# A change to a kernel

A Trainium2 kernel in raw Bass. Each change is traced through the code before it is run; then its result is given, and at the end why.

## The inputs

The reference program's inputs, by name, type and shape:

~~~text
x: float32 [4, 512, 256]
ctx_1024: float32 [4, 1601, 256]
L0_attn_Wq: float32 [256, 1024]
L0_attn_Wk: float32 [256, 1024]
L0_attn_Wv: float32 [256, 1024]
L0_attn_Wo: float32 [1024, 256]
L0_attn_bo: float32 [256]
L0_attn_rel_pos_bias: float32 [16, 256]
L0_xattn_Wq: float32 [256, 256]
L0_xattn_bq: float32 [256]
L0_xattn_Wkv: float32 [512, 256]
L0_xattn_bkv: float32 [512]
L0_xattn_q_gamma: float32 [16]
L0_xattn_k_gamma: float32 [16]
L0_ffn_classifier_weight: float32 [40, 256]
L0_ffn_e_score_correction_bias: float32 [40]
L0_ffn_gate_up_proj: float32 [40, 256, 256]
L0_ffn_down_proj: float32 [32, 256, 128]
~~~

## The kernel

This version passes the check below. Parts that the changes do not touch are left out, as marked.

~~~python
import math
from collections import namedtuple
from contextlib import ExitStack
import concourse.bass as bass
from concourse import mybir
F32 = mybir.dt.float32
F32R = mybir.dt.float32r
I32 = mybir.dt.int32
ALU = mybir.AluOpType
ACT = mybir.ActivationFunctionType
AX = mybir.AxisListType
P = 128
B, T, D = 4, 512, 256
KD = D // P
TT = T // P
H = 16
DH = 64
# ... lines 18 to 23 left out
E_ROUTED, E_ALL, TOP_K, INTER = 32, 40, 6, 128
ROUTE_SCALE = 2.5
TILES = B * TT
LN_EPS = 1e-5
RMS_EPS = 1.1920928955078125e-07
RSQRT_MAGIC = 0x5F3759DF
REGION = B * T
# ... lines 31 to 40 stand in the diff
class Chain:
    def __init__(self, eng, sem):
        self.eng, self.sem, self.n = eng, sem, 0
    def then_wait(self, ins):
        self.n += 1
        ins.then_inc(self.sem, 1)
        self.eng.wait_ge(self.sem, self.n)
def rsqrt(dve, chain, out, x, tmp, done=None):
# ... lines 49 to 51 left out
        chain.then_wait(dve.scalar_tensor_tensor(out=tmp, in0=out, scalar=-0.5, in1=out,
                                                 op0=ALU.mult, op1=ALU.mult))
        chain.then_wait(dve.tensor_tensor(tmp, tmp, x, ALU.mult))
        last = dve.scalar_tensor_tensor(out=out, in0=tmp, scalar=1.5, in1=out,
                                        op0=ALU.add, op1=ALU.mult)
# ... lines 57 to 60 left out
def layernorm(dve, chain, out, x, tiles, stats, mean_var, var, rstd, tmp, done=None):
    for t in range(tiles):
        last = dve.bn_stats(stats[:, t, :], x[:, t, :])
    chain.then_wait(last)
    for t in range(tiles):
        last = dve.bn_aggr(mean_var[:, t, :], stats[:, t, :])
# ... lines 67 to 69 left out
    for t in range(tiles):
        last = dve.tensor_scalar(out[:, t, :], x[:, t, :], mean_var[:, t, 0:1], rstd[:, t:t + 1],
                                 ALU.subtract, ALU.mult)
# ... lines 73 to 79 stand in the diff
    SLOTS = 6
    SCORES = 3
    OUTS = PAIRS + 2
    BIAS_W = T + P
    NORM_X_AT = 12
    LOAD_X_AT = 15
    ADD_BO_AT = 20
    LOAD_XN_AT = 27
    LOADS_AT = STEPS * B - 5
    HALVES_AT = STEPS * B + 3
    NORM_AT = STEPS * B + 5
    FIRST = 26 - STEPS
    LAST = STEPS * B + LOAD_X_AT + 1
    CLEARED = E_ROUTED * B * T // P // (STEPS * B)
# ... lines 94 to 113 left out
    with ExitStack() as ctx:
        def sb(name, shape, dt=F32):
            return ctx.enter_context(nc.sbuf_tensor("sa_" + name, shape, dt))
        def bank(name):
            return ctx.enter_context(nc.psum_tensor("sa_" + name, [P, 512], F32))
        def sem(name):
            return held.enter_context(nc.semaphore("sa_" + name))
# ... lines 121 to 123 left out
        wo_sb = sb("wo", [P, PAIRS, D])
        bo_row = sb("bo", [P, D])
# ... lines 126 to 144 left out
        sums = sb("sums", [P, 2 * STEPS])
        recip = sb("recip", [P, 2 * STEPS])
        blank = sb("blank", [P, ROW])
# ... lines 148 to 183 left out
        filled = sem("filled")
# ... lines 185 to 187 left out
        def wait_out(eng, f):
            if act_out[f]:
                eng.wait_ge(fill_out_act, act_out[f])
            if dve_out[f]:
                eng.wait_ge(fill_out, dve_out[f])
# ... lines 193 to 198 left out
        def pt_blocks(h, r):
            at = pt_at(h, 0, r)
# ... lines 201 to 204 left out
        def value_step(s):
            pair, at = divmod(s - LAG_PV - (TT - 1), TT)
            return (pair, at) if 0 <= pair < PAIRS * B and at in (0, 2) else None
        def run_sync(sp, first_loads):
            sp.dma_start(xn[:], x[0].rearrange("(t p) d -> p t d", p=P)).then_inc(xn_in, 16)
            sp.dma_start(ext[:, P:P + BIAS_LEN], bias_rev).then_inc(bias_in, 16)
            for n, (r, w) in enumerate(zip(raw, (wq, wk, wv))):
                sp.dma_start(r.rearrange("p (c n) -> p c n", c=KD),
                             w.rearrange("(c p) n -> p c n", p=P)).then_inc(w_in[n], 16)
                if n == 0:
                    sp.wait_ge(ext_done, 2)
                    sp.dma_start(ext_scratch, ext).then_inc(ext_out, 16)
            sp.wait_ge(ext_out, 16)
            def load_toeplitz(p):
                sp.dma_start(toeplitz[:, 2 * p:2 * p + 2, :],
                             bass.AP(ext_scratch.tensor, 2 * p * BIAS_W + 1,
                                     [[1, P], [BIAS_W, 2], [1, T]])).then_inc(toep_in[p], 16)
            load_toeplitz(0)
            sp.dma_start(x_sb[:], x[0].rearrange("(t p) d -> p t d", p=P)).then_inc(x_in, 16)
            sp.dma_start(bo_row[:], bo.partition_broadcast(P)).then_inc(bo_in, 16)
            def clear_rows(first, blocks):
                sp.dma_start(rows[1 + first * P:1 + (first + blocks) * P, :]
                             .rearrange("(n p) w -> p n w", p=P),
                             blank[:].unsqueeze(1).to_broadcast([P, blocks, ROW])).then_inc(filled, 16)
            for s in range(FIRST, LAST):
                b, i = divmod(s, STEPS)
                if 0 <= s < STEPS * B:
                    if s == 0:
# ... lines 233 to 243 stand in the diff
                    clear_rows(CLEARED * STEPS * B, 1)
                    for p in range(1, PAIRS):
                        load_toeplitz(p)
                    sp.dma_start(wo_sb[:], wo.rearrange("(c p) n -> p c n", p=P)).then_inc(wo_in, 16)
# ... lines 248 to 253 left out
                if i == LOAD_X_AT and b >= 1:
                    sp.wait_ge(fill_out, dve_out[fill_at["y", b - 1, TT - 1]])
                    sp.dma_start(x1[b - 1].rearrange("(t p) d -> p t d", p=P), x_sb[:]
                                 ).then_inc(x1_out, 16)
                    if b < B:
# ... lines 259 to 265 stand in the diff
            pool.affine_select(out=ident[:], in_=ident[:], compare_op=ALU.not_equal, fill=1.0,
                               base=0, pattern=[[-1, P]], channel_multiplier=1
                               ).then_inc(ident_ready, 1)
            pool.memset(blank[:], 0.0).then_inc(blank_ready, 1)
            pool.wait_ge(bo_in, 16)
            for s in range(STEPS * B):
                b, i = divmod(s, STEPS)
                for t in (2 * s, 2 * s + 1):
                    h, r, w = tile_of(t)
                    col = t % (2 * STEPS)
# ... lines 276 to 278 left out
                if i == ADD_BO_AT:
                    pool.wait_ge(x_in, 16 * (b + 1))
                    pool.tensor_tensor(x_sb[:], x_sb[:], bo_row[:].unsqueeze(1)
                                       .to_broadcast([P, TT, D]), ALU.add).then_inc(x_bo_ready, 1)
        def run_tensor(pe):
            def product(out, parts, chunks):
# ... lines 285 to 291 left out
            def fill(this):
# ... lines 293 to 309 left out
                elif kind == "v":
                    half, t = divmod(i, TT)
# ... lines 312 to 324 left out
            def scores(s):
# ... lines 326 to 332 left out
                for n, (u, v) in enumerate(((q_hi, k_hi), (q_hi, k_lo), (q_lo, k_hi))):
                    for a in range(2):
                        rows = slice(a * DH, (a + 1) * DH)
# ... lines 336 to 376 left out
        def run_scalar(act):
            def high(this):
# ... lines 379 to 386 left out
                elif kind == "v":
                    half, t = divmod(i, TT)
# ... lines 389 to 395 left out
            def exps(t):
# ... lines 397 to 399 left out
                act.activation(probs[:, t % SLOTS, 0:w], probs[:, t % SLOTS, 0:w], ACT.Exp,
                               bias=neg_max[:, i:i + 1], scale=-1.0,
                               accum_out=sums[:, i:i + 1]).then_inc(exp_ready, 1)
# ... lines 403 to 422 left out
        def run_vector(dve, first_halves, first_norm):
            chain = Chain(dve, dve_chain)
            def low(this):
# ... lines 426 to 437 left out
                if kind == "xt":
                    dve.tensor_tensor(xt_lo[:, i, :], pf[f % 2][:], xt_hi[:, i, :].bitcast(F32),
                                      ALU.subtract).then_inc(fill_out, 1)
                    return
                hi, lo = ((q_hi, q_lo), (k_hi, k_lo))[kind == "k"]
                dve.tensor_tensor(lo[pair % 2][:], pf[f % 2][:], hi[pair % 2][:].bitcast(F32),
                                  ALU.subtract).then_inc(fill_out, 1)
# ... lines 445 to 490 left out
            for n, (r, hi, lo) in enumerate(zip(raw, w_hi, w_lo)):
# ... lines 492 to 495 left out
                dve.tensor_tensor(lo[:].rearrange("p c n -> p (c n)"), r,
                                  hi[:].rearrange("p c n -> p (c n)").bitcast(F32),
                                  ALU.subtract).then_inc(w_ready, 1)
            for s in range(FIRST + 1, LAST):
# ... lines 500 to 510 left out
                if 0 <= s < STEPS * B:
                    dve.wait_ge(exp_ready, 2 * s + 2)
                    dve.reciprocal(recip[:, 2 * i:2 * i + 2], sums[:, 2 * i:2 * i + 2]
# ... lines 514 to 528 left out
        def weights_used(eng):
            eng.wait_ge(fill_psum, fill_at["k", B - 1, PAIRS - 1] + 1)
        def finished(eng):
# ... lines 532 to 538 stand in the diff
def cross_attention(nc, held, finished, psum_left, x1, ctx_t, wq_t, bq, wkv_t, bkv, q_gamma, k_gamma, x2, cls_t, score_bias, rows,
                    picked, sent):
    SAFE = 40.0
    ROWS = 2 * XD
# ... lines 543 to 547 left out
    LAG_PV = 2
    RING = 6
    TURNED = 3
    Q_RING = 6
# ... lines 552 to 562 stand in the diff
    CUTS = -(-KT // 2)
    CUT_AT = {4: 2, 6: 3, 12: 4, 17: 5, 21: 6}
# ... lines 565 to 569 left out
    CUT_Q_AT = [16, 29]
    LOAD_AT = {5: 4, 7: 5, 13: 6}
    LOAD_NEXT_AT = {18: 0, 22: 1, 32: 2, 34: 3}
    LOAD_X_AT = 15
    STORE_AT = 6
    NORM_X_AT = 44
# ... lines 576 to 582 stand in the diff
    ROUTE_CONSTS_AT = (B - 2, 36)
# ... lines 584 to 590 stand in the diff
    SENDS_IN_16 = 24
    WEIGHTS_AT = (B - 1, 21)
# ... lines 593 to 597 left out
    def quad(j):
        b, r = divmod(j, SLOTS)
# ... lines 600 to 602 left out
    def step_of(b, s):
        if (b, s) in ROUTE:
            return ROUTE[b, s]
# ... lines 606 to 612 left out
    act_out, dve_out, prepared, before = {}, {}, {}, {}
# ... lines 614 to 635 left out
    with ExitStack() as ctx:
        def sb(name, shape, dt=F32):
            return ctx.enter_context(nc.sbuf_tensor("xa_" + name, shape, dt))
        def sem(name):
            return held.enter_context(nc.semaphore("xa_" + name))
# ... lines 641 to 648 left out
        wq_sb = sb("wq", [P, KD, D])
# ... lines 650 to 703 left out
        at = ROUTED * TT * ROW
# ... lines 705 to 770 left out
        def wait_out(eng, f):
            if act_out[f]:
                eng.wait_ge(prep_out_act, act_out[f])
            if dve_out[f]:
                eng.wait_ge(prep_out, dve_out[f])
# ... lines 776 to 794 left out
        def run_sync(sp, first_weights):
# ... lines 796 to 799 left out
            for b in range(-1, B + 1):
                nb = b + 1
                for s in slots_of(b):
# ... lines 803 to 819 left out
                    if (b, s) in ROUTE_LOAD_AT:
# ... lines 821 to 828 left out
                        sp.dma_start(xr[r], x2[r].rearrange("(t p) d -> p t d", p=P)).then_inc(xr_in[r], 16)
# ... lines 830 to 832 left out
                    if (b, s) in ROUTE_STORE_AT:
                        r = ROUTE_STORE_AT[b, s]
                        sp.wait_ge(xr_done, r + 1)
                        sp.dma_start(x2[r].rearrange("(t p) d -> p t d", p=P), xr[r]).then_inc(xr_out, 16)
        def run_gpsimd(pool, more_consts):
            chain = Chain(pool, pool_chain)
            def cut(batch, g):
                i, n, count = (CUTS * batch + g) % 2, cut_size(g), CUTS * batch + g
                pool.wait_ge(ctx_in[i], 16 * (count // 2 + 1))
                before_b, before_g = divmod(count - 2, CUTS)
                pool.wait_ge(prep_psum, fill_of(before_b, "kv", min(2 * before_g + 1, KT - 1)) + 1)
# ... lines 844 to 854 left out
            def norm_k(batch, c):
# ... lines 856 to 858 left out
                pool.tensor_tensor(heads, heads, rms[g][0:m, i * H:(i + 1) * H].unsqueeze(2)
                                   .to_broadcast([m, H, XD]), ALU.mult).then_inc(kn_ready, 1)
                pool.wait_ge(kn_ready, batch * KT + c + 1)
            def split_k(batch, c):
                m, g, i = rows_of(c), c // 4, c % 4
                slot = (batch * KT + c) % TURNED
                if c >= TURNED:
                    pool.wait_ge(prep_psum, fill_of(batch, "kt", c - TURNED) + 1)
# ... lines 867 to 886 left out
            def numbered(dst, pattern, base, channel):
                n = math.prod(count for _, count in pattern)
                chain.then_wait(pool.iota(numbers[:, 0:n], pattern=pattern, base=base,
                                          channel_multiplier=channel))
                made = numbers[:, 0:n]
                if len(pattern) == 2:
                    made = made.rearrange("p (a b) -> p a b", b=pattern[1][1])
                chain.then_wait(pool.tensor_copy(dst, made))
# ... lines 895 to 979 left out
        def run_tensor(pe):
            def keys_values(batch, c, bank):
                m, count, i = rows_of(c), CUTS * batch + c // 2, c % 2
# ... lines 983 to 1016 left out
            def turn_q(batch, n, bank):
                half, g, part = n // 4, n // 2 % 2, (q_hi, q_lo)[n % 2]
# ... lines 1019 to 1080 left out
            def scores(j, shifted):
# ... lines 1082 to 1085 left out
                parts = [q_aug[0][:, (4 * b + g) % Q_RING, :], q_aug[1][:, (4 * b + g) % Q_RING, :]]
                if shifted:
                    parts.append(q_shift[:, g, :])
                for k, q in enumerate(parts):
                    for i in range(4):
                        rows = slice(ROWS * i, ROWS * (i + 1))
# ... lines 1092 to 1112 left out
            def largest(b):
                if b >= 1:
                    pe.wait_ge(probs_ready, 2 * SLOTS * b)
                for n in range(2 * H * TT):
                    h, t, half = n // (2 * TT), n // 2 % TT, n % 2
                    count = 2 * H * TT * b + n
                    if count >= 2:
                        pe.wait_ge(max_ready, count - 1)
                    rows = slice(ROWS * (h % 4), ROWS * (h % 4 + 1))
                    for i in range(2):
                        at = SPAN_AT[2 * half + i]
# ... lines 1124 to 1164 left out
        def run_scalar(act):
# ... lines 1166 to 1196 left out
            def high_first(s):
# ... lines 1198 to 1226 left out
                if s in CUT_Q_AT:
                    half, n = CUT_Q_AT.index(s), TT * H // 2
# ... lines 1229 to 1254 left out
        def first_halves(dve):
# ... lines 1256 to 1258 left out
            for g in range(2):
                dve.wait_ge(ct0_hi_done, g + 1)
                dve.tensor_tensor(ct_lo[g][:], raw[g][:], ct_hi[g][:].bitcast(F32),
                                  ALU.subtract).then_inc(ct_ready, 1)
# ... lines 1263 to 1274 left out
        def run_vector(dve):
# ... lines 1276 to 1316 left out
            def pick(r, logits):
                chain.then_wait(dve.tensor_reduce(tmp[:], logits, AX.X, ALU.max))
                chain.then_wait(dve.tensor_tensor(picks, logits, tmp[:].unsqueeze(2).to_broadcast([P, TT, E_ALL]),
                                                  ALU.subtract))
                dve.memset(choice[:, :, E_ALL:], HUGE).then_inc(prep_out, 1)
                first = counted[r % 2][:, 0:E_ALL]
                if r == 0:
                    last = dve.memset(first.bitcast(F32), 0.0)
                else:
                    last = dve.tensor_copy(first, counted[1 - r % 2][:, TT * E_ALL:].bitcast(F32))
                last.then_inc(shifted, 1)
            def choose(r):
# ... lines 1329 to 1331 left out
                chain.then_wait(dve.tensor_tensor(picks, picks, rstd[:].unsqueeze(2).to_broadcast([P, TT, E_ALL]),
                                                  ALU.mult))
                dve.wait_ge(router_in, 32)
                chain.then_wait(dve.tensor_tensor(choice[:, :, 0:E_ALL], picks, bias_row.unsqueeze(1)
# ... lines 1336 to 1449 left out
            def shift(b):
                for n in range(2 * H * TT):
                    h, t, half = n // (2 * TT), n // 2 % TT, n % 2
# ... lines 1453 to 1466 left out
            def low_first(s):
# ... lines 1468 to 1482 left out
                if s in CUT_Q_AT:
                    half, n = CUT_Q_AT.index(s), TT * H // 2
                    dve.wait_ge(q0_hi_done, half + 1)
# ... lines 1486 to 1492 left out
            for b in range(-1, B + 1):
# ... lines 1494 to 1499 left out
                for s in slots_of(b):
# ... lines 1501 to 1523 left out
                    if s == NORM_Q_AT:
                        chain.then_wait(dve.tensor_tensor(
                            q_heads, q_heads, rms_q[:].unsqueeze(2).to_broadcast([P, TT * H, XD]),
                            ALU.mult))
                    if s == GAIN_Q_AT:
                        dve.tensor_tensor(q_heads, q_heads, gain[:].unsqueeze(1)
                                          .to_broadcast([P, TT * H, XD]), ALU.mult
# ... lines 1531 to 1533 left out
        def through(eng):
            eng.wait_ge(x2_part, QUADS * B)
        def stored(eng):
            eng.wait_ge(xr_out, 16 * ROUTED)
        def sent_ready(eng):
# ... lines 1539 to 1545 stand in the diff
    FAR = 1.0e6
    TO_TILES = 1.5 * 2 ** 23 * P
    ZEROS = 16
    X_RING = 6
    T_RING = 3
    H_RING = 3
# ... lines 1552 to 1558 stand in the diff
    ALONE = 12
    TOKENS_AT = {48: 0, 56: 1, 64: 2}
    FIRST_WEIGHTS = 22
# ... lines 1562 to 1574 stand in the diff
        def skip(name, n=None):
            sb("skip_" + name, [P, (SKIPS[name] if n is None else n) // 4])
        def sem(name):
            return held.enter_context(nc.semaphore("mo_" + name))
# ... lines 1579 to 1584 left out
        numbers = sb("numbers", [P, E_ROUTED * TILES], I32)
# ... lines 1586 to 1589 left out
        spare_at = sb("spare_at", [P, N_TILES])
        is_late = sb("is_late", [P, 1])
# ... lines 1592 to 1598 stand in the diff
        xt = sb("xt", [P, KD, T])
        same = sb("same", [P, TT, TOP_K, E_ALL])
        choice = sb("choice", [P, TT, E_ALL + SENTINELS])
# ... lines 1602 to 1629 left out
        found = sb("found", [P, 2])
        at_e = sb("at_e", [P, 2])
# ... lines 1632 to 1638 stand in the diff
        dest = sb("dest", [P, N_TILES], I32)
        skip("end_rows", 64)
        w_all = sb("w_all", [P, E_ROUTED * (KD * 2 * INTER + D)])
        DOWN_AT = E_ROUTED * KD * 2 * INTER
        acc = sb("acc", [P, TT * LAST, D])
# ... lines 1644 to 1647 left out
        y = [sb(f"y{i}", [P, D]) for i in range(Y_RING)]
        hit = sb("hit", [P, 2, TOP_K])
        hits = sb("hits", [P, 2, 2, TOP_K])
# ... lines 1651 to 1657 stand in the diff
        dve_chain = sem("dve_chain")
        early_psum = sem("early_psum")
# ... lines 1660 to 1680 left out
        gu_ready = sem("gu_ready")
        y_psum = sem("y_psum")
# ... lines 1683 to 1689 stand in the diff
        def tokens(c):
# ... lines 1691 to 1699 stand in the diff
            at, n = lo * KD * 2 * INTER, (hi - lo) * KD * 2 * INTER
            sp.dma_start(w_all[:, at:at + n], gate_up_p[:, at:at + n]).then_inc(w_in, 16)
# ... lines 1702 to 1714 stand in the diff
            kept.through(sp)
            load_weights(sp, FIRST_WEIGHTS, E_ROUTED)
            for i in range(2):
                at = i * E_ROUTED // 2 * D
                sp.dma_start(w_all[:, DOWN_AT + at:DOWN_AT + at + E_ROUTED // 2 * D],
                             down_p[:, at:at + E_ROUTED // 2 * D]).then_inc(w_in, 16)
            kept.stored(sp)
            sp.wait_ge(sent[0], 16 * SENT_BEFORE)
            sp.wait_ge(steer_ready, 1)
            for t in range(N_TILES):
                if t == EARLY:
                    sp.wait_ge(sent[1], 16 * TT * TOP_K)
                if t in TOKENS_AT:
# ... lines 1728 to 1761 stand in the diff
                sp.dma_start(out_v[:, CHUNK * c:CHUNK * (c + 1), :],
                             tokens(c).rearrange("p (t d) -> p t d", d=D)).then_inc(out_done, 16)
            sp.wait_ge(out_done, 16 * TILES // CHUNK)
        def more_consts(pool):
            chain = Chain(pool, pool_chain)
            def numbered(dst, pattern, base, channel):
                n = math.prod(count for _, count in pattern)
                chain.then_wait(pool.iota(numbers[:, 0:n], pattern=pattern, base=base,
                                          channel_multiplier=channel))
                made = numbers[:, 0:n]
                if len(pattern) == 2:
                    made = made.rearrange("p (a b) -> p a b", b=pattern[1][1])
                chain.then_wait(pool.tensor_copy(dst, made))
# ... lines 1775 to 1782 left out
            chain.then_wait(pool.tensor_copy(earlier_r[:], earlier[:]))
            chain.then_wait(pool.memset(region_at[:, E_ROUTED:], FAR))
# ... lines 1785 to 1794 stand in the diff
            pool.memset(caps[:, 1:2], float(E_ROUTED - 1))
            pool.memset(first_row[:, 1:2], 0.0)
            pool.nop().then_inc(const_ready, 1)
        def early_tiles(pool):
            chain = Chain(pool, early_ready)
            late = is_late[:].to_broadcast([P, E_ROUTED])
# ... lines 1801 to 1805 left out
            pool.tensor_copy(counted[:, 0, :], picked[:].bitcast(F32))
# ... lines 1807 to 1810 left out
            chain.then_wait(pool.tensor_scalar(filled_n, counts[:], TO_TILES, 1.0 / P, ALU.subtract, ALU.mult))
            held = early_n[2]
            for i in range(5):
                at = ZEROS - 2 ** i
                chain.then_wait(pool.tensor_tensor(early_n[i % 2][:, ZEROS:], held[:, ZEROS:],
                                                   held[:, at:at + E_ROUTED], ALU.add))
                held = early_n[i % 2]
            filled = held[:, ZEROS:]
            chain.then_wait(pool.tensor_scalar(taken[:], filled, float(EARLY), None, ALU.min))
            chain.then_wait(pool.tensor_tensor(swap[:], taken[:], filled, ALU.add))
            chain.then_wait(pool.tensor_scalar(swap[:], swap[:], -1.0, float(EARLY), ALU.mult, ALU.add))
            chain.then_wait(pool.tensor_tensor(swap[:], swap[:], late, ALU.mult))
            chain.then_wait(pool.tensor_tensor(early_ends[:], swap[:], filled, ALU.add))
            chain.then_wait(pool.tensor_copy(swap[:], filled_n))
            chain.then_wait(pool.tensor_tensor(swap[:, 0:E_ROUTED - 1], swap[:, 0:E_ROUTED - 1], taken[:, 1:], ALU.add))
            chain.then_wait(pool.tensor_tensor(swap[:, 0:E_ROUTED - 1], swap[:, 0:E_ROUTED - 1],
                                               taken[:, 0:E_ROUTED - 1], ALU.subtract))
            chain.then_wait(pool.tensor_tensor(swap[:], swap[:], late, ALU.mult))
            chain.then_wait(pool.tensor_tensor(swap[:], swap[:], filled_n, ALU.subtract))
# ... lines 1830 to 1832 left out
            chain.then_wait(pool.tensor_tensor(first_row[:, 0:1], first_row[:, 0:1], tile_no[:], ALU.add))
            chain.then_wait(pool.tensor_scalar(first_row[:, 0:1], first_row[:, 0:1], float(P), 1.0,
# ... lines 1835 to 1854 stand in the diff
            assert early_tiles(pool) == EARLY_STEPS
            pool.wait_ge(row_ready, 1)
            for n in range(TT * TOP_K):
                t, k = divmod(n, TOP_K)
                pool.indirect_dma_start(
                    out=rows, out_offset=bass.IndirectOffsetOnAxis(ap=place_i[:, t, k:k + 1], axis=0),
                    in_=packed[:, t, :], in_offset=None).then_inc(sent[1], 16)
# ... lines 1862 to 1864 left out
            for tile in range(2 * (TT * TOP_K - ALONE), N_TILES):
                send_tile(pool, tile)
        def run_tensor(pe):
# ... lines 1868 to 1871 left out
            kept.sent_ready(pe)
            pe.matmul(banks[:, 2, 0:E_ROUTED], ones_r[:], picked[:, 0:E_ROUTED], start=True, stop=True
                      ).then_inc(early_psum, 1)
            pe.wait_ge(kept.router_in, 32)
# ... lines 1876 to 1919 left out
            def front(t):
# ... lines 1921 to 1924 left out
                for half in range(2):
                    for c in range(KD):
                        at = c * 2 * INTER + half * INTER
# ... lines 1928 to 1996 left out
        def run_vector(dve):
# ... lines 1998 to 2016 left out
            chain.then_wait(dve.tensor_tensor(scores[:], logits, class_mean[:], ALU.subtract))
            chain.then_wait(dve.tensor_reduce(row_max[:], scores[:], AX.X, ALU.max))
            chain.then_wait(dve.tensor_tensor(scores[:], scores[:], row_max[:].unsqueeze(2)
# ... lines 2020 to 2023 left out
            dve.wait_ge(kept.router_in, 32)
# ... lines 2025 to 2028 left out
            chain.then_wait(dve.tensor_tensor(scores[:], scores[:], row_rec[:].unsqueeze(2)
                                              .to_broadcast([P, TT, E_ALL]), ALU.mult))
            chain.then_wait(dve.tensor_tensor(choice[:, :, 0:E_ALL], scores[:], kept.bias_row.unsqueeze(1)
# ... lines 2032 to 2051 left out
            chain.then_wait(dve.tensor_scalar(n_tiles, ends[:], TO_TILES, 1.0 / P, ALU.subtract, ALU.mult))
            held = all_n[2]
            for i in range(5):
                at = ZEROS - 2 ** i
                chain.then_wait(dve.tensor_tensor(all_n[i % 2][:, ZEROS:], held[:, ZEROS:],
                                                  held[:, at:at + E_ROUTED], ALU.add))
                held = all_n[i % 2]
# ... lines 2059 to 2069 left out
            dve.tensor_tensor(diag[:], ident[:].unsqueeze(1).to_broadcast([P, 2, P]),
                              at_e[:].unsqueeze(2).to_broadcast([P, 2, P]), ALU.mult).then_inc(diag_ready, 1)
# ... lines 2072 to 2075 left out
            dve.tensor_copy(steer[:], banks[0:1, 5, 0:2 * N_TILES]).then_inc(steer_ready, 1)
            chain.then_wait(dve.tensor_scalar(row_no[:], banks[:, 5, 0:N_TILES], tile_no[:], None, ALU.add))
# ... lines 2078 to 2081 left out
            chain.then_wait(dve.tensor_tensor(place[:], ranks, region_at[:].unsqueeze(1)
                                              .to_broadcast([P, TT, E_ALL]), ALU.add))
# ... lines 2084 to 2087 left out
            chain.then_wait(dve.tensor_tensor(
                same[:], place[:].unsqueeze(2).to_broadcast([P, TT, TOP_K, E_ALL]),
                six[:, :, 0:TOP_K].unsqueeze(3).to_broadcast([P, TT, TOP_K, E_ALL]), ALU.is_equal))
            chain.then_wait(dve.tensor_tensor(
                same[:], same[:], weights[:].unsqueeze(2).to_broadcast([P, TT, TOP_K, E_ALL]), ALU.mult))
            chain.then_wait(dve.tensor_tensor(meta[:, :, 0, :], six[:, :, 0:TOP_K], trash_at[:], ALU.min))
            dve.tensor_copy(place_i[:], meta[:, :, 0, :])
            dve.tensor_reduce(meta[:, :, 1, :], same[:], AX.X, ALU.add).then_inc(row_ready, 1)
            def owned(t):
# ... lines 2097 to 2106 stand in the diff
                chain.then_wait(dve.tensor_tensor(
                    hits[:], xs[:, i:i + 2, D + TOP_K:].rearrange("p t (a k) -> p t a k", k=TOP_K),
                    hit[:].unsqueeze(2).to_broadcast([P, 2, 2, TOP_K]), ALU.mult))
                chain.then_wait(dve.tensor_reduce(own[:, t:t + 2, :], hits[:], AX.X, ALU.add))
                dve.tensor_tensor(dest[:, t:t + 2], own[:, t:t + 2, 1], spare_at[:, t:t + 2], ALU.max
                                  ).then_inc(own_ready, 2)
            def gate(t):
                dve.wait_ge(silu_ready, t + 1)
                if t >= H_RING:
# ... lines 2116 to 2151 stand in the diff
    ext_scratch = nc.dram_tensor("extended_bias", (H, T + P), F32).ap()
# ... lines 2153 to 2174 stand in the diff
                own.sync(sp, first_loads)
                cross.sync(sp, first_weights)
                mixed.sync(sp)
            @block.gpsimd
            def _(pool):
                own.gpsimd(pool)
                cross.gpsimd(pool, more_consts)
                mixed.gpsimd(pool)
            @block.tensor
            def _(pe):
                own.tensor(pe)
                cross.tensor(pe)
                mixed.tensor(pe)
            @block.scalar
            def _(act):
                own.scalar(act)
                cross.scalar(act)
                mixed.scalar(act)
            @block.vector
            def _(dve):
                own.vector(dve, first_halves, first_norm)
                cross.vector(dve)
                mixed.vector(dve)
# ... lines 2198 to 2233 left out
~~~

## The check

Each version is built for the chip and then run in the instruction-level simulator with its race detector on. The run must end, and the outputs must be finite and agree with the reference within bounds. A version can fail by a data race, a semaphore race, a deadlock, NaN or inf, wrong values, a read of memory that it has not written, or a refusal by the build. The simulator fills memory that was never written with NaN and refuses most reads of bytes that still belong to an earlier tile. The race detector takes semaphore waits and drains, with what follows from them, as order. Queue order serves between TensorE's matmuls and transposes, except in the row-tile case below; on another engine it does not order a compute instruction's write after an earlier compute instruction's read, whatever the distance. It also counts as data races, when nothing orders them, two engines on one PSUM bank and 32-partition quadrant, reads included; two matmuls from different row tiles of one tiling mode into one bank and quadrant; and two Pool instructions in which different Q7 cores both read or both write the same 16 partitions, the cores being counted from each operand's start partition. A wait on an engine's compute instruction covers its earlier compute instructions. Most reads of SBUF or PSUM bytes last written under another tensor's name are refused, padding included.

## Change 1, to the kernel above

~~~diff
--- before.py
+++ after.py
@@ -31,10 +31,7 @@
 N_TILES = TILES * TOP_K + E_ROUTED
 IDLE = 1 + E_ROUTED * REGION
 TRASH = IDLE + P
-LANES = 3
-PLAIN = 80
-SPARE = P
-SLOT_ROWS = PLAIN * P
+SLOT_ROWS = N_TILES * P
 ROW = D + 3 * TOP_K
 Programs = namedtuple("Programs", "sync gpsimd tensor scalar vector")
 Kept = namedtuple("Kept", "x_sb cls bias_row router_in through stored sent_ready")
@@ -73,7 +70,7 @@
         if done is not None and t % TT == TT - 1:
             last.then_inc(done, 1)
     return last
-def self_attention(nc, held, x, wq, wk, wv, wo, bo, bias_rev, ext_scratch, x1, rows, parts, slots):
+def self_attention(nc, held, x, wq, wk, wv, wo, bo, bias_rev, ext_scratch, x1, rows, slots):
     STEPS = PAIRS * TT
     LAG_T = 2
     LAG_PV = 4
@@ -233,11 +230,8 @@
                         sp.wait_ge(blank_ready, 1)
                     sp.wait_ge(s_psum, 2 * s + 1)
                     clear_rows(CLEARED * s, CLEARED)
-                    if s < LANES * (1 + TILES):
-                        lane, n = divmod(s, 1 + TILES)
-                        sp.dma_start(parts[lane][n * P:(n + 1) * P, :], blank[:, 0:D]).then_inc(filled, 16)
-                    elif s < LANES * (1 + TILES) + TOP_K * TILES // 2:
-                        n = SLOT_ROWS + 2 * P * (s - LANES * (1 + TILES))
+                    if s < TOP_K * TILES // 2:
+                        n = SLOT_ROWS + 2 * P * s
                         sp.dma_start(slots[n:n + 2 * P, :].rearrange("(n p) d -> p n d", p=P),
                                      blank[:, 0:D].unsqueeze(1).to_broadcast([P, 2, D])).then_inc(filled, 16)
                 if s == 0:
@@ -259,7 +253,7 @@
                         sp.wait_ge(x1_out, 16 * b)
                         sp.dma_start(x_sb[:], x[b].rearrange("(t p) d -> p t d", p=P)).then_inc(x_in, 16)
             sp.wait_ge(x1_out, 16 * B)
-            sp.wait_ge(filled, 16 * (STEPS * B + 1 + LANES * (1 + TILES) + TOP_K * TILES // 2))
+            sp.wait_ge(filled, 16 * (STEPS * B + 1 + TOP_K * TILES // 2))
         def run_gpsimd(pool):
             pool.memset(ident[:], 0.0).then_inc(zeroed, 1)
             pool.wait_ge(zeroed, 1)
@@ -532,7 +526,7 @@
             eng.wait_ge(fill_psum, len(what))
             eng.wait_ge(fill_out, dve_out[-1])
             eng.wait_ge(x1_out, 16 * B)
-            eng.wait_ge(filled, 16 * (STEPS * B + 1 + LANES * (1 + TILES)))
+            eng.wait_ge(filled, 16 * (STEPS * B + 1 + TOP_K * TILES // 2))
         def psum_left(eng):
             eng.wait_ge(fill_out, dve_out[-1])
         return Programs(run_sync, run_gpsimd, run_tensor, run_scalar, run_vector), weights_used, finished, psum_left
@@ -552,11 +546,11 @@
     SPAN = 402
     SPAN_AT = [0, 400, 800, M_KEYS - SPAN]
     PLAN = [("kv", 0), ("kv", 1), ("kv", 2), ("kv", 3), ("o", 0), ("x", 0), ("x", 1), ("kv", 4),
-            ("q", 0), ("q", 1), ("kv", 5), None, ("kv", 6), ("kt", 0), ("kt", 1), ("kv", 7),
+            ("q", 0), ("q", 1), ("kv", 5), ("kv", 6), ("kv", 7), ("kt", 0), ("kt", 1), None,
             ("kt", 2), ("o", 0), ("kv", 8), ("kt", 3), ("kv", 9), ("kv", 10), ("kv", 11), ("kv", 12),
-            ("qt", 0), ("qt", 1), ("qt", 2), ("qt", 3), ("kt", 4), ("kt", 5), ("o", 0), ("kt", 6),
+            ("qt", 0), ("qt", 1), ("qt", 2), ("qt", 3), None, ("kt", 4), ("o", 0), ("kt", 5), ("kt", 6),
             ("kt", 7), ("kt", 8), ("kt", 9), ("kt", 10), ("kt", 11), ("kt", 12), ("qt", 4), ("qt", 5),
-            ("qt", 6), ("qt", 7), None, ("o", 0), None, None, None, None, None, None, None, None]
+            None, ("qt", 6), ("o", 0), None, None, None, ("qt", 7), None, None, None, None]
     RMS_AT = [4, 16, 23, 26]
     NORM_K_AT = [7, 8, 9, 10, 19, 20, 21, 22, 26, 27, 28, 29, 30]
     SPLIT_AFTER = 3
@@ -576,7 +570,7 @@
     O_AT = 4
     PRO_BANKS = [6, 7, 0, 1, 2, 3, 4, 5]
     ROUTED = B - 1
-    ROUTE = {(B - 2, 42): ("rx", 0, 0), (B - 2, 44): ("rx", 0, 1), (B - 2, 45): ("rl", 0, 0),
+    ROUTE = {(B - 2, 44): ("rx", 0, 0), (B - 2, 45): ("rx", 0, 1), (B - 2, 46): ("rl", 0, 0),
              (B - 2, 51): ("rk", 0, 0), (B - 1, 6): ("rx", 1, 0), (B - 1, 7): ("rx", 1, 1),
              (B - 1, 10): ("rl", 1, 0), (B - 1, 19): ("rk", 1, 0), (B - 1, 22): ("rx", 2, 0),
              (B - 1, 23): ("rx", 2, 1), (B - 1, 26): ("rl", 2, 0), (B - 1, 32): ("rk", 2, 0)}
@@ -584,7 +578,7 @@
     ROUTE_LOADS_AT = (B - 2, 30)
     ROUTE_LOAD_AT = {(B - 2, 30): 0, (B - 2, 32): 1, (B - 1, 16): 2}
     ROUTE_NORM_AT = {(B - 2, 38): 0, (B - 1, 1): 1, (B - 1, 17): 2}
-    ROUTE_EXP_AT = {(B - 2, 48): 0, (B - 1, 12): 1, (B - 1, 28): 2}
+    ROUTE_EXP_AT = {(B - 2, 49): 0, (B - 1, 12): 1, (B - 1, 28): 2}
     ROUTE_STORE_AT = {(B - 1, 5): 0, (B - 1, 20): 1, (B - 1, 36): 2}
     SEND_FROM = 2
     SEND_LAG = 3
@@ -1539,7 +1533,7 @@
             eng.wait_ge(row_ready, ROUTED)
         return (Programs(run_sync, run_gpsimd, run_tensor, run_scalar, run_vector), first_loads, first_halves,
                 first_norm, Kept(x_sb, cls, bias_row, router_in, through, stored, sent_ready))
-def experts(nc, held, kept, sent, x2, gate_up_p, down_p, rows, parts, slots, picked, out):
+def experts(nc, held, kept, sent, x2, gate_up_p, down_p, rows, slots, picked, out):
     SENTINELS = 2
     LAST = B - 1
     HUGE = 3.0e38
@@ -1552,7 +1546,7 @@
     W_RING = 3
     Y_RING = 16
     SCATTERS = 8
-    SUM_LOADS = TILES // 2
+    SUMMED = [n // 3 for n in range(7 * 3)] + [7, 7, 8]
     EARLY = 40
     AHEAD = 2
     SENT_BEFORE = LAST * TT * TOP_K
@@ -1562,13 +1556,6 @@
     EARLY_STEPS = 24
     SKIPS = {"x": 4096, "to_send": 4608 + 288 + 14 * D * 4 - TILES * D * 4}
     CHUNK = 2
-    SLOT_RING = 4
-    SLOT_LOADS = [(c, k) for c in range(TILES // CHUNK) for k in range(0, TOP_K, 2)]
-    SLOTS_FROM = PLAIN + 12
-    SLOT_LOAD_AT = [SLOTS_FROM + 7 * n // 5 for n in range(len(SLOT_LOADS))]
-    SLOT_ADD_AT = [t - 2 for t in SLOT_LOAD_AT]
-    LAST_TILES = range(N_TILES - LANES, N_TILES)
-    SLOT_LOADS_EACH = len(SLOT_LOADS) // SLOT_RING
     with ExitStack() as ctx:
         def sb(name, shape, dt=F32):
             return ctx.enter_context(nc.sbuf_tensor("mo_" + name, shape, dt))
@@ -1592,7 +1579,6 @@
         late_rows = sb("late_rows", [P, 1])
         caps = sb("caps", [P, 2])
         first_row = sb("first_row", [P, 2])
-        slot_base = sb("slot_base", [P, TOP_K])
         skip("end_consts", 2400)
         skip("x")
         packed = sb("packed", [P, TT, ROW])
@@ -1632,7 +1618,7 @@
         diag = sb("diag", [P, 2, P])
         row_no = sb("row_no", [P, N_TILES])
         steer = sb("steer", [1, 2 * N_TILES], I32)
-        slot_part = sb("slot_part", [P, SLOT_RING, 2, CHUNK * D])
+        skip("sums", TILES * D * 4)
         skip("to_send")
         xs = sb("xs", [P, X_RING, ROW])
         own = sb("own", [P, N_TILES, 2])
@@ -1651,7 +1637,6 @@
         own_x = kept.x_sb
         banks = ctx.enter_context(nc.psum_tensor("mo_banks", [P, 8, 512], F32))
         acc_in = sem("acc_in")
-        slot_added = sem("slot_added")
         w_in = sem("w_in")
         const_ready = sem("const_ready")
         pool_chain = sem("pool_chain")
@@ -1683,7 +1668,7 @@
         own_ready = sem("own_ready")
         y_ready = sem("y_ready")
         y_sent = [sem(f"y_sent{i}") for i in range(SCATTERS)]
-        parts_in = [sem(f"parts_in{i}") for i in range(SUM_LOADS)]
+        parts_in = [sem(f"parts_in{i}") for i in range(SUMMED[-1] + 1)]
         out_ready = sem("out_ready")
         out_done = sem("out_done")
         meta = packed[:, :, D:].rearrange("p t (a k) -> p t a k", k=TOP_K)
@@ -1691,9 +1676,12 @@
             t = CHUNK * c
             chunk = own_x[:, t - TT * LAST:t - TT * LAST + CHUNK, :] if t >= TT * LAST else acc[:, t:t + CHUNK, :]
             return chunk.rearrange("p t d -> p (t d)")
-        def part(c, lane, n=1):
-            at = lane * TILES * D + c * CHUNK * D
-            return w_all[:, at:at + n * CHUNK * D]
+        def pick(b, k):
+            at = (b * TOP_K + k) * TT * D
+            return w_all[:, at:at + TT * D]
+        def pick_landed(eng, b, k):
+            i = SUMMED[b * TOP_K + k]
+            eng.wait_ge(parts_in[i], 16 * SUMMED.count(i))
         def batch_tokens(b):
             return (own_x[:] if b == LAST else acc[:, TT * b:TT * (b + 1), :]).rearrange("p t d -> p (t d)")
         def load_weights(sp, lo, hi):
@@ -1702,13 +1690,7 @@
         def first_weights(sp):
             load_weights(sp, 0, FIRST_WEIGHTS // 2)
             load_weights(sp, FIRST_WEIGHTS // 2, FIRST_WEIGHTS)
-        def batch_landed(eng, n, b):
-            eng.wait_ge(parts_in[n * B + b], 16 * (1 + (SLOT_LOADS_EACH if n == 0 else 0)))
-        def chunk_landed(eng, c):
-            eng.wait_ge(parts_in[c], 16 * (2 + (SLOT_LOADS_EACH if c < B else 0)))
         slot_rows = slots[SLOT_ROWS:, :].rearrange("(k p t) d -> p k (t d)", k=TOP_K, p=P)
-        def lane_rows(lane):
-            return parts[lane][SPARE:, :].rearrange("(p t) d -> p (t d)", p=P)
         def tile_landed(eng, t):
             eng.wait_ge(y_sent[t % SCATTERS], 16 * (t // SCATTERS + 1))
         def run_sync(sp):
@@ -1728,34 +1710,18 @@
                     b = TOKENS_AT[t]
                     sp.dma_start(acc[:, TT * b:TT * (b + 1), :], x2[b].rearrange("(t p) d -> p t d", p=P)
                                  ).then_inc(acc_in, 16)
-                if t == SLOTS_FROM:
-                    for n in range(PLAIN - SCATTERS, PLAIN):
-                        tile_landed(sp, n)
-                for n, (c, k) in enumerate(SLOT_LOADS):
-                    if SLOT_LOAD_AT[n] == t:
-                        if n >= SLOT_RING:
-                            sp.wait_ge(slot_added, n - SLOT_RING + 1)
-                        sp.dma_start(slot_part[:, n % SLOT_RING, :, :],
-                                     slot_rows[:, k:k + 2, c * CHUNK * D:(c + 1) * CHUNK * D]
-                                     ).then_inc(parts_in[n % SLOT_RING], 16)
                 if t >= X_RING:
                     sp.wait_ge(t_psum, t - X_RING + 1)
                     sp.wait_ge(own_ready, t - X_RING + 1)
                 at = sp.value_load(steer[0:1, t:t + 1], min_val=1, max_val=IDLE)
                 sp.dma_start(xs[:, t % X_RING, :], rows[bass.ds(at, P), :]).then_inc(xs_in[t % X_RING], 16)
             sp.wait_ge(gu_ready, N_TILES)
-            for n, t in enumerate(LAST_TILES):
-                lane = t % LANES
+            for t in range(N_TILES - SCATTERS, N_TILES):
                 tile_landed(sp, t)
-                if n < LANES - 1:
-                    for b in range(B):
-                        sp.dma_start(part(2 * b, lane, 2), lane_rows(lane)[:, TT * b * D:TT * (b + 1) * D]
-                                     ).then_inc(parts_in[n * B + b], 16)
-                else:
-                    for c in range(TILES // CHUNK):
-                        batch_landed(sp, c // B, c % B)
-                        sp.dma_start(part(c, lane), lane_rows(lane)[:, c * CHUNK * D:(c + 1) * CHUNK * D]
-                                     ).then_inc(parts_in[c], 16)
+            for b in range(B):
+                for k in range(TOP_K):
+                    sp.dma_start(pick(b, k), slot_rows[:, k, TT * b * D:TT * (b + 1) * D]
+                                 ).then_inc(parts_in[SUMMED[b * TOP_K + k]], 16)
             out_v = out.rearrange("b (t p) d -> p (b t) d", p=P)
             for c in range(TILES // CHUNK):
                 sp.wait_ge(out_ready, c + 1)
@@ -1785,10 +1751,8 @@
             numbered(region_at[:, 0:E_ROUTED], [[REGION, E_ROUTED]], 1, 0)
             numbered(trash_at[:], [[P * TOP_K, TT], [P, TOP_K]], TRASH + TT * LAST * TOP_K * P, 1)
             numbered(spare_no[:], [[1, TT], [B * T, TOP_K]], SLOT_ROWS + TT * LAST, TILES)
-            numbered(slot_base[:], [[B * T, TOP_K]], SLOT_ROWS - SPARE, 0)
             numbered(tile_no[:], [[0, 1]], 0, 1)
-            numbered(spare_at[:, 0:PLAIN], [[P, PLAIN]], 0, 1)
-            numbered(spare_at[:, PLAIN:], [[0, N_TILES - PLAIN]], 0, 1)
+            numbered(spare_at[:], [[P, N_TILES]], 0, 1)
             chain.then_wait(pool.tensor_scalar(is_late[:], tile_no[:], float(EARLY), None, ALU.is_ge))
             pool.tensor_scalar(late_rows[:], is_late[:], -float(P), None, ALU.mult)
             pool.memset(caps[:, 0:1], float(IDLE))
@@ -1835,20 +1799,13 @@
                                                ALU.mult, ALU.add))
             return chain.n
         def send_tile(pool, t):
-            if t >= PLAIN + LANES:
-                tile_landed(pool, t - LANES)
-            elif t >= SCATTERS:
+            if t >= SCATTERS:
                 tile_landed(pool, t - SCATTERS)
             pool.wait_ge(own_ready, t + 1)
             pool.wait_ge(y_ready, t + 1)
-            if t < PLAIN:
-                pool.indirect_dma_start(
-                    out=slots, out_offset=bass.IndirectOffsetOnAxis(ap=dest[:, t:t + 1], axis=0),
-                    in_=y[t % Y_RING][:], in_offset=None).then_inc(y_sent[t % SCATTERS], 16)
-                return
             pool.indirect_dma_start(
-                out=parts[t % LANES], out_offset=bass.IndirectOffsetOnAxis(ap=dest[:, t:t + 1], axis=0),
-                in_=y[t % Y_RING][:], in_offset=None, compute_op=ALU.add).then_inc(y_sent[t % SCATTERS], 16)
+                out=slots, out_offset=bass.IndirectOffsetOnAxis(ap=dest[:, t:t + 1], axis=0),
+                in_=y[t % Y_RING][:], in_offset=None).then_inc(y_sent[t % SCATTERS], 16)
         def run_gpsimd(pool):
             kept.through(pool)
             kept.stored(pool)
@@ -2097,10 +2054,6 @@
                 i = t % X_RING
                 for n in (t, t + 1):
                     dve.wait_ge(xs_in[n % X_RING], 16 * (n // X_RING + 1))
-                if t >= PLAIN:
-                    slot_no = xs[:, i:i + 2, D + 2 * TOP_K:]
-                    dve.tensor_tensor(slot_no, slot_no, slot_base[:].unsqueeze(1).to_broadcast([P, 2, TOP_K]),
-                                      ALU.subtract)
                 chain.then_wait(dve.tensor_tensor(hit[:], xs[:, i:i + 2, D:D + TOP_K],
                                                   row_no[:, t:t + 2].unsqueeze(2).to_broadcast([P, 2, TOP_K]),
                                                   ALU.is_equal))
@@ -2116,36 +2069,27 @@
                     dve.wait_ge(y_psum, t - H_RING + 1)
                 dve.tensor_tensor(hidden_t[t % H_RING][:], banks[:, 2 + t % 2, P:2 * P], silu[t % 2][:], ALU.mult
                                   ).then_inc(h_ready, 1)
-            def add_slots(n):
-                c, i = SLOT_LOADS[n][0], n % SLOT_RING
-                dve.wait_ge(parts_in[i], 16 * (n // SLOT_RING + 1))
-                chain.then_wait(dve.tensor_tensor(tokens(c), tokens(c), slot_part[:, i, 0, :], ALU.add))
-                chain.then_wait(dve.tensor_tensor(tokens(c), tokens(c), slot_part[:, i, 1, :], ALU.add))
-                dve.nop().then_inc(slot_added, 1)
             for t in range(N_TILES):
                 if t % 2 == 0:
                     owned(t)
                 gate(t)
-                if t == SLOT_ADD_AT[0]:
-                    dve.wait_ge(acc_in, 16 * LAST)
-                for n in range(len(SLOT_LOADS)):
-                    if SLOT_ADD_AT[n] == t:
-                        add_slots(n)
             chain.then_wait(dve.tensor_reduce(zero_w[:], weights[:, :, E_ROUTED:], AX.X, ALU.add))
             for t in range(TT):
                 last = dve.scalar_tensor_tensor(out=own_x[:, t, :], in0=packed[:, t, 0:D],
                                                 scalar=zero_w[:, t:t + 1], in1=own_x[:, t, :],
                                                 op0=ALU.mult, op1=ALU.add)
             chain.then_wait(last)
-            for n, t in enumerate(LAST_TILES[:-1]):
-                for b in range(B):
-                    batch_landed(dve, n, b)
-                    last = dve.tensor_tensor(batch_tokens(b), batch_tokens(b), part(2 * b, t % LANES, 2), ALU.add)
-                chain.then_wait(last)
-            for c in range(TILES // CHUNK):
-                chunk_landed(dve, c)
-                dve.tensor_tensor(tokens(c), tokens(c), part(c, LAST_TILES[-1] % LANES), ALU.add
-                                  ).then_inc(out_ready, 1)
+            dve.wait_ge(acc_in, 16 * LAST)
+            for b in range(B):
+                for k in range(TOP_K - 1):
+                    pick_landed(dve, b, k)
+                    chain.then_wait(dve.tensor_tensor(batch_tokens(b), batch_tokens(b), pick(b, k), ALU.add))
+                pick_landed(dve, b, TOP_K - 1)
+                for half in range(TT // CHUNK):
+                    c = b * TT // CHUNK + half
+                    dve.tensor_tensor(tokens(c), tokens(c),
+                                      pick(b, TOP_K - 1)[:, half * CHUNK * D:(half + 1) * CHUNK * D], ALU.add
+                                      ).then_inc(out_ready, 1)
         return Programs(run_sync, run_gpsimd, run_tensor, run_scalar, run_vector), first_weights, more_consts
 def decoder_layer(nc, x, ctx_t, wq, wk, wv, wo, bo, bias_rev, xwq_t, xbq, xwkv_t, xbkv, q_gamma,
                   k_gamma, cls_t, score_bias, gate_up_p, down_p, out):
@@ -2153,22 +2097,21 @@
     x1 = nc.dram_tensor("x1", (B, T, D), F32).ap()
     x2 = nc.dram_tensor("x2", (B, T, D), F32).ap()
     rows = nc.dram_tensor("rows", (TRASH + TILES * TOP_K * P, ROW), F32).ap()
-    parts = [nc.dram_tensor(f"parts{i}", (SPARE + B * T, D), F32).ap() for i in range(LANES)]
     slots = nc.dram_tensor("slots", (SLOT_ROWS + TOP_K * B * T, D), F32).ap()
     with nc.sbuf_tensor("picked", [P, E_ALL], F32R) as picked, nc.semaphore("sent0") as sent0, \
             nc.semaphore("sent1") as sent1:
-        layers(nc, x, wq, wk, wv, wo, bo, bias_rev, ext_scratch, x1, rows, parts, slots, ctx_t, xwq_t, xbq, xwkv_t,
+        layers(nc, x, wq, wk, wv, wo, bo, bias_rev, ext_scratch, x1, rows, slots, ctx_t, xwq_t, xbq, xwkv_t,
                xbkv, q_gamma, k_gamma, x2, cls_t, score_bias, picked, (sent0, sent1), gate_up_p, down_p, out)
-def layers(nc, x, wq, wk, wv, wo, bo, bias_rev, ext_scratch, x1, rows, parts, slots, ctx_t, xwq_t, xbq, xwkv_t,
+def layers(nc, x, wq, wk, wv, wo, bo, bias_rev, ext_scratch, x1, rows, slots, ctx_t, xwq_t, xbq, xwkv_t,
            xbkv, q_gamma, k_gamma, x2, cls_t, score_bias, picked, sent, gate_up_p, down_p, out):
     with ExitStack() as held:
         own, weights_used, finished, psum_left = self_attention(
-            nc, held, x, wq, wk, wv, wo, bo, bias_rev, ext_scratch, x1, rows, parts, slots)
+            nc, held, x, wq, wk, wv, wo, bo, bias_rev, ext_scratch, x1, rows, slots)
         cross, first_loads, first_halves, first_norm, kept = cross_attention(
             nc, held, finished, psum_left, x1, ctx_t, xwq_t, xbq, xwkv_t, xbkv, q_gamma, k_gamma, x2, cls_t,
             score_bias, rows, picked, sent)
         mixed, first_weights, more_consts = experts(
-            nc, held, kept, sent, x2, gate_up_p, down_p, rows, parts, slots, picked, out)
+            nc, held, kept, sent, x2, gate_up_p, down_p, rows, slots, picked, out)
         with nc.Block() as block:
             @block.sync
             def _(sp):
~~~

### Trace

1. Diff, in order.
- Constants: `LANES`, `PLAIN`, `SPARE` go; `SLOT_ROWS = N_TILES * P`.
- Self attention: `parts` clears go; slot clears move to `s < TOP_K * TILES // 2`; both `filled` counts change.
- `PLAN` is reordered; the batch-0 routing moves to slots 44, 45, 46, with its exp at 49.
- Experts: `SUMMED` replaces `SUM_LOADS`; the `SLOT_*` constants, `slot_base`, `slot_part` and `slot_added` go; `skip("sums")` comes; `parts_in` has a new length.
- Helpers `pick` and `pick_landed` replace `part` and the landed helpers; sync, `spare_at`, `send_tile`, `owned` and the vector tail follow.
- `parts` leaves the DRAM tensors and every printed signature.

2. Clears. `N_TILES` = 16·6 + 32 = 128, so `SLOT_ROWS` = 16384. `STEPS` is 32 and `STEPS * B` is 128 (`CLEARED` = 4). Slot clears run for s = 0..47, 256 rows each: s = 0 starts at 16384, s = 47 ends at 16384 + 12288 = 28672, the end of `slots`. The clears give 128 + 1 + 48 = 177 increments, which is what both waits name. `finished` now asks for the whole count. Could that stall? The queue raising it is in `own.sync`, gated by `s_psum` from `own.tensor`, and the same function already awaits `x1_out` in full; no cycle appears.

3. Scatter rows. `spare_at` is 128·t + p, from 0 to 16383, distinct for every tile and partition. `spare_no` is 16384 + 12 + t + 2048k + 16p, at most 28671. `ALU.max` of own and spare therefore picks the real slot whenever there is one, and no index repeats. Slots of tokens routed to non-routed experts keep the cleared zero. All values are far below 2^24, so fp32 is exact. The removed `slot_base` subtraction served only the lanes; dropping it leaves real slot numbers for all tiles.

4. Scatter semaphores. `send_tile` for t ≥ 8 waits `tile_landed(t - 8)`, so each `y_sent[i]` has one scatter in flight. Tile 8 waits for 16, tile 64 for 128, tile 127 for 16·15 = 240. The sync queue then waits for tiles 120..127, i.e. 256 on all eight: all 128 scatters have landed before any slot read. Clears come earlier than the scatters because the sync queue waits for `filled` before the `xs` loads that feed `own_ready`.

5. The loads into `w_all`. `pick(b, k)` starts at (6b + k)·1024; the last ends at 24·1024 = 24576. `w_all` has 32·(512 + 256) = 24576 columns: it fits exactly, but now covers the down weights from 16384, which the old `part` (12288 columns) did not. Can a down matmul still be reading? Tile 127's scatter waits `y_ready` 128, which follows its evacuation and so its down matmul; a wait on that covers earlier TensorE work. `gu_ready` at 128 covers gate/up. Closed by `tile_landed(sp, t)`, which stands before the first `pick` load. Source `slot_rows[:, k, 1024b:1024(b+1)]` is [128, 1024], as is the destination.

6. Counts. `SUMMED` is 0,0,0,…,6,6,6,7,7,8: 24 entries, nine semaphores. Several DMAs share one semaphore in flight, which the Trainium skill warns about in its DMA page when a wait takes an intermediate value. Here `16 * SUMMED.count(i)` is 48, 32 or 16, always the full total, so no partial reading occurs. Semaphores: `parts_in` gains one, `slot_added` drops one; the total is unchanged.

7. Vector tail. `acc_in` is awaited at 48, all three loads, before the first addition to `acc`. `own_x` is finished by `chain.then_wait(last)`. For b = 0, k = 0..4 each add is chained; then half 0 and half 1 write chunks 0 and 1. For b = 3, chunks 6 and 7 are `own_x` tokens 0:2 and 2:4, matching `pick(3, 5)[:, 0:512]` and `[512:1024]`. `out_ready` reaches 8, as the store loop asks. Removing `add_slots` takes its `parts_in` waits with it, and no reader remains.

8. `PLAN` length. Rows now hold 8, 8, 8, 9, 8 and 11 entries: 52, as before. `o` stays at 4, 17, 30, 43. New None slots are 15, 28, 41, 44, 45, 46, 48..51, so routing at 44, 45, 46, 51 displaces nothing.

9. Fill order. kv6 and kv7 come at 11 and 12; both need cut 3 (slot 6). Cut 5 at 17 waits for kv7, now earlier. kt5 is at 31 and split 8, also at 31, waits for it: does Pool hold TensorE up? kt5 needs split 5, at 28; this batch's cuts are over by 21, so TensorE gets there. kt8 at 34 needs split 8, which waits for kt5. No cycle.

10. Queries and routing. qt4..7 stand at 39, 40, 42, 47, after the cut at 29. Their ring places are those of the current batch's groups 0 and 1, whose last score slot is 25. qt7 now falls between `rl` (46) and exp (49); `pick` raises `prep_out` in its fill's turn. The sequence 46, 49, 51 keeps its order. Where `choose` is called is left out.

11. Layout. `slot_part` was 4·2·512·4 = 16384 bytes and `skip("sums")` is 16·256·4 = 16384: equal. `slot_base` was 24 bytes ahead of `skip("end_consts", 2400)`, so later tensors start slightly lower. Could `packed` then reach into `kept.x_sb`, which `skip("x")` appears to guard? The addresses in cross attention are left out, and so is the slack of the skips; nothing printed shows an overlap.

12. Names. No printed line still uses `LANES`, `parts`, `PLAIN` or `slot_base`. The y ring's reuse wait is left out but uses an unchanged mapping.

13. Weighing. No fault follows from the printed lines. The riskiest new access is the overwrite of the down weights by `pick`, closed by the waits on tiles 120..127 before it. What remains open is the small shift of layout and the retimed fills, where any failure would be an overlap or a stall. The forecast is a pass.

Verdict before the run: it passes the check (chance of passing: 79 in 100).

### Result

The version read memory that it had not written, or went out of bounds.

~~~text
RuntimeError: Attempt to read data for sbuf tensor xa_x (id: 45) accessed memory that's potentially conflicting with
  - mo_packed (line 1561, 
~~~

## Trying a fix

Step 11 asked this and left it open. The cut message puts `mo_packed` over `xa_x`, that is `kept.x_sb`. Without `slot_base`, `packed` sits at least 24 bytes lower, likely over the end of `x_sb`. A skip of equal shape restores every address; `slot_part` was already replaced by exactly 16384 bytes.

~~~diff
--- before.py
+++ after.py
@@ -1580,4 +1580,5 @@
         caps = sb("caps", [P, 2])
         first_row = sb("first_row", [P, 2])
+        skip("slot_base", 24)
         skip("end_consts", 2400)
         skip("x")
~~~

The new skip is a float tensor of six columns at the place of `slot_base`, so whatever padding the allocator adds, `packed` and every later tensor return to the addresses of the passing version. The space total is the old one and no semaphore count moves. What remains is a second fault that this read hid, such as a race in the `pick` loads or the retimed fills; the waits recounted in the trace make that unlikely. Chance of passing: 87 in 100.

The patched version passed the check.

The pass confirms that returning the removed bytes ends the refusal, and that no second fault stood behind it in the simulator; it settles nothing about a chip. "Likely over the end of `x_sb`" guesses at a left-out address. The patch cures the fault, adds no order and keeps the rest of the change.

## Why change 1 failed

The rule comes from the check: most reads of bytes last written under another tensor's name are refused. A chip would be harmed too, though not run: the tail reads `packed[:, t, 0:D]` and `own_x[:, t, :]` together, so both must be live and cannot share bytes. Before the change, the bytes of `slot_base` and the hand-sized skips together held `packed` clear of `kept.x_sb`.

The trace in hindsight. Step 11 failed. It asked the right question, "Could `packed` then reach into `kept.x_sb`", and noted that `slot_base` was 24 bytes, then closed with "nothing printed shows an overlap". It treated the slack of the skip as left out and let the shift pass as an open point.

The size was printed: "x" is 4096 in `SKIPS`, and `own_x`, indexed as TT rows of D fp32, is 4·256·4 = 4096. A skip equal to the tensor that it steps over leaves no room inside it. The base address of `xa_x` and some of the tensors ahead of the skip were not printed, so the overlap was a strong inference, not a proof. Checking that `skip("sums")` equals the old `slot_part` settled that one swap and left the 24 bytes uncompensated.

Step 13 repeats the error, ranking the `w_all` overwrite as the riskiest access and leaving the shift open beside the retimed fills. The patched version passes with those fills and loads unchanged. The recounted figures in steps 2 to 8 hold: 177 increments, 24576 columns, 24 entries of `SUMMED`, 52 of `PLAN`. Step 12 is too wide about `parts`: the name still stands in `def product(out, parts, chunks)` and in `parts.append(q_shift[:, g, :])`, where it is local and has nothing to do with the removed DRAM tensors.

To carry over. When a change removes a tensor from a layout that steps over live buffers with hand-sized skips, add up the bytes ahead of every later tensor. If a skip is exactly as large as the buffer it protects, treat any uncompensated shift, even 24 bytes, as a likely overlap.
